# A change to a kernel

A Trainium2 kernel in raw Bass. Each change is traced through the code before it is run; then its result is given, and at the end why.

## The inputs

From the reference program:

~~~python
kernel_name = 'mk_xattn_seq_d4_seqx_r8_47b00c'
~~~

The reference program's inputs, by name, type and shape:

~~~text
x: float32 [16, 56, 256]
ctx_1024: float32 [16, 1500, 128]
pos_1xS: int32 [1, 56]
mask_BxS2_bk0: bool [16, 1500]
mask_BxS_ik0: int32 [16, 56]
L0_xattn_W_mem: float32 [256, 128]
L0_xattn_W_gate: float32 [256, 512]
L0_xattn_b_gate: float32 [256]
L0_xattn_norm_w: float32 [256]
L1_xattn_ln_q_g: float32 [256]
L1_xattn_ln_q_b: float32 [256]
L1_xattn_Wq: float32 [256, 1024]
L1_xattn_Wkv: float32 [128, 2048]
L1_xattn_Wo: float32 [1024, 256]
L1_xattn_attn_gate: float32 [1]
L1_xattn_ln_ff_g: float32 [256]
L1_xattn_ln_ff_b: float32 [256]
L1_xattn_W1: float32 [256, 1024]
L1_xattn_W2: float32 [1024, 256]
L1_xattn_ff_gate: float32 [1]
L2_xattn_ln_in_w: float32 [256]
L2_xattn_ln_post_attn_w: float32 [256]
L2_xattn_ln_post_cross_w: float32 [256]
L2_xattn_v_qkv: float32 [256, 768]
L2_xattn_l_qkv: float32 [256, 768]
L2_xattn_v_dense: float32 [256, 256]
L2_xattn_l_dense: float32 [256, 256]
L2_xattn_cq_w: float32 [256, 128]
L2_xattn_ckv_w: float32 [128, 256]
L2_xattn_cdense_w: float32 [128, 256]
L2_xattn_v_gate: float32 [256, 688]
L2_xattn_v_up: float32 [256, 688]
L2_xattn_v_down: float32 [688, 256]
L2_xattn_l_gate: float32 [256, 688]
L2_xattn_l_up: float32 [256, 688]
L2_xattn_l_down: float32 [688, 256]
L3_xattn_ln_q_g: float32 [256]
L3_xattn_ln_q_b: float32 [256]
L3_xattn_Wq: float32 [256, 1024]
L3_xattn_Wkv: float32 [128, 2048]
L3_xattn_Wo: float32 [1024, 256]
L3_xattn_attn_gate: float32 [1]
L3_xattn_ln_ff_g: float32 [256]
L3_xattn_ln_ff_b: float32 [256]
L3_xattn_W1: float32 [256, 1024]
L3_xattn_W2: float32 [1024, 256]
L3_xattn_ff_gate: float32 [1]
~~~

## The kernel

This version passes the check below. Parts that the changes do not touch are left out, as marked.

~~~python
import numpy as np
import concourse.bass as bass
from concourse import mybir
from concourse.alu_op_type import AluOpType as ALU
from contextlib import ExitStack
F32 = mybir.dt.float32
F32R = mybir.dt.float32r
BF16 = mybir.dt.bfloat16
U8 = mybir.dt.uint8
I32 = mybir.dt.int32
ACT = mybir.ActivationFunctionType
AX = mybir.AxisListType
B, S, D, C, KEYS = 16, 56, 256, 128, 1500
PAD = 64
NT = B * PAD // 128
HEADS = 16
HQ = HEADS * S
RT = HQ // 128
KP, KT = 125, 12
CH = 3
CHK = KEYS // CH
DH = 64
INNER = HEADS * DH
FF = 4 * D
HD2, CHD = 16, 8
II = 688
IT = [(i, min(128, II - i)) for i in range(0, II, 128)]
VECTORS = [f"L{l}_{n}" for l in (1, 3) for n in ("ln_q_g", "ln_q_b", "ln_ff_g", "ln_ff_b")] + [
    "L2_ln_in_w", "L2_ln_post_attn_w", "L2_ln_post_cross_w"]
BIG = 3.3895313892515355e38
HALF = B // 2
class Tally:
    def __init__(self, handle):
        self.handle, self.count = handle, 0
class Point:
    def __init__(self, tally, value, loop=None):
        self.tally, self.value, self.loop = tally, value, loop
class Loop:
    def __init__(self, trips, tallies):
        self.trips, self.at_start, self.per = trips, {s: s.count for s in tallies}, {}
    def close(self):
        for s, c in self.at_start.items():
            self.per[s] = s.count - c
            s.count += (self.trips - 1) * self.per[s]
class Queue:
    def __init__(self, tally, step):
        self.step = step
        self.items, self.stack, self.tally, self.held, self.loop = [], [], tally, [], None
        self.last = None
    def do(self, fn, *waits, tally=None, by=1, quiet=False, apart=False):
        waits = self.held + list(waits)
        self.held = []
        s = None if quiet else (tally or self.tally)
        if s:
            s.count += by
        self.items.append((fn, [w for w in waits if w], s, by, apart))
        p = Point(s, s.count, self.loop) if s else None
        if p:
            self.last = p
        return p
    def wait(self, *points):
        self.held += list(points)
def emit(eng, items, step):
    def write(items, it, loop):
        waited = {}
        for item in items:
            if isinstance(item[0], Loop):
# ... lines 68 to 70 left out
                continue
            fn, waits, s, by, apart = item
            need, on_register = {}, False
            for w in waits:
# ... lines 75 to 82 left out
            for (sig, per), value in need.items():
                if waited.get((sig, per), -1) >= value:
                    continue
                waited[(sig, per)] = value
                eng.wait_ge(sig.handle, it * per + value if per else value)
                on_register = on_register or (per and loop is not None)
            if on_register and apart:
# ... lines 90 to 96 left out
class Program:
    def __init__(self, nc, ctx):
        self.nc, self.ctx, self.tallies = nc, ctx, []
        self.pe, self.act, self.dve, self.pool, self.sp = (
            Queue(self.tally(n), self.tally(n + "_step")) for n in ("s_pe", "s_act", "s_dve", "s_pool", "s_sp"))
        self.queues = [self.pe, self.act, self.dve, self.pool, self.sp]
        self.psum = [ctx.enter_context(nc.psum_tensor(f"bank{i}", [128, 512], F32)) for i in range(8)]
        self.bank_free = [None] * 8
        self.next_bank = 0
    def tally(self, name):
        s = Tally(self.ctx.enter_context(self.nc.semaphore(name)))
        self.tallies.append(s)
        return s
    def sbuf(self, name, width, dt=F32, scope=None):
        return (scope or self.ctx).enter_context(self.nc.sbuf_tensor(name, [128, width], dt))[:, :]
    def join(self, *more):
        last = [q.last for q in self.queues[:4]]
        for q in self.queues[:4]:
            q.wait(*last, *more)
        return last
    def bank(self):
        i = self.next_bank
        self.next_bank = (i + 1) % 8
        return i, self.psum[i], self.bank_free[i]
    def open_loop(self, trips):
        loop = Loop(trips, self.tallies)
        for q in self.queues:
            q.stack.append(q.items)
            q.items, q.loop = [], loop
        return loop
    def close_loop(self, loop):
        loop.close()
        for q in self.queues:
            body, q.items = q.items, q.stack.pop()
            q.items.append((loop, body))
            q.loop = None
def view(ap, dims, **sizes):
    return ap.rearrange(dims, **sizes)
def build(nc, io, out):
    ctx = ExitStack()
    with ctx:
        p = Program(nc, ctx)
        pe, act, dve, pool, sp = p.queues
        X = p.sbuf("x_nat", NT * D).rearrange("p (t d) -> p t d", t=NT)
        QO_flat = p.sbuf("q_and_o", B * HQ)
        QO = QO_flat.rearrange("p (b r) -> p b r", b=B)
        kt_raw = p.sbuf("ctx_T", KEYS)
        kn_raw = p.sbuf("ctx_nat", KT * C)
        mask_raw = p.sbuf("mask_bytes", KEYS, U8)
        value_w = p.sbuf("value_weights", INNER)
        ident = p.sbuf("ident", 128)
        vecs = p.sbuf("vectors", 2 * len(VECTORS))
        gates = p.sbuf("gates", 4)
        mv = p.sbuf("stats", NT * 6).rearrange("p (t s) -> p t s", t=NT)
        mean_var = p.sbuf("mean_var", NT * 2).rearrange("p (t s) -> p t s", t=NT)
        st = p.sbuf("row_stats", 8 * NT).rearrange("p (a t) -> p a t", t=NT)
        expert = p.sbuf("expert", 2 * NT).rearrange("p (a t) -> p a t", t=NT)
        rope = p.sbuf("rope", 2 * HD2)
        causal = p.sbuf("causal", S)
        head8 = p.sbuf("head8", HEADS)
        head16 = p.sbuf("head16", 8)
        mx = p.sbuf("row_max", 2 * 8).rearrange("p (a c) -> p a c", a=2)
        self_st = p.sbuf("self_stats", 3 * 16).rearrange("p (k c) -> p k c", k=3)
        dense = ExitStack()
        XT = p.sbuf("x_T", 4 * B * PAD, scope=dense).rearrange("p (k n) -> p k n", k=4)
        A = p.sbuf("area", 12 * B * PAD, scope=dense)
        W = p.sbuf("weights", 10240, scope=dense)
        small = p.sbuf("small", 640, scope=dense)
        dense.close()
        l0_p_T = [A[:, i * 3072:(i + 1) * 3072].rearrange("p (k c) -> p k c", k=KT) for i in range(2)]
        l0_scores = [A[:, 6144 + i * KEYS:6144 + (i + 1) * KEYS] for i in range(2)]
        l0_zeros = A[:, 9144:9144 + KEYS]
        att = ExitStack()
        def parts(name, width):
            return [[p.sbuf(f"{name}_{part}{i}", width, F32R, scope=att) for i in range(2)]
                    for part in ("high", "low")]
        KTs, KNs, QSs = parts("keys_T", KEYS), parts("keys_nat", KT * C), parts("q_stage", 256)
        PTs = [[x.rearrange("p (k c) -> p k c", k=KT) for x in both] for both in parts("p_T", KT * 256)]
        SB = [p.sbuf(f"scores{i}", KEYS, scope=att) for i in range(2)]
        MB = [p.sbuf(f"mask{i}", KEYS, BF16, scope=att) for i in range(2)]
        att.close()
        s_const = p.tally("s_const")
        s_w = {n: p.tally(f"s_w_{n}") for n in ("l0", "l0b", "l1a", "l1b", "l2a", "l2b", "l3a", "l3b")}
        s_out = p.tally("s_out")
        def load(dst, src, sig, *waits):
            return sp.do(lambda e, it: e.dma_start(dst, src), *waits, tally=sig, by=16)
        def vec(name, k):
            c = 2 * VECTORS.index(name) + k
            return vecs[:, c:c + 1]
        L0W = W[:, 8192:10240]
        w_mem = L0W[:, 0:2 * C].rearrange("p (k c) -> p k c", k=2)
        w_memT = L0W[:, 256:512]
        w_gateT = L0W[:, 512:1536].rearrange("p (k n) -> p k n", k=4)
        b_gate = L0W[:, 1536:1792]
        norm_w = L0W[:, 1792:2048]
        x0T = XT[:, 0:2, :].rearrange("p k (b q) -> p k b q", b=B)
        load(w_mem, io["W_mem"].rearrange("(k p) c -> p k c", p=128), s_w["l0"])
        load(XT[:, 0:2, :], io["xT"], s_w["l0"])
        load(ident, io["ident"], s_w["l0"])
        def gated_names(l):
            return {n: f"L{l}_{n}" for n in ("ln_q_g", "ln_q_b", "ln_ff_g", "ln_ff_b")}
        ctx_rows = io["ctx"].rearrange("b (p k) c -> b p (k c)", p=KP)
        def memory_attention(tag, per_trip, units, groups, q_src, dest, kt_buf, kn_buf, copy_q, peel):
            nb, U, G = per_trip, len(units), len(groups)
            sp.wait(*[q.last for q in p.queues[:4]])
            trips = B // nb
            kt_sig = [p.tally(f"s_{tag}_kt{i}") for i in range(nb)]
            kn_sig = [p.tally(f"s_{tag}_kn{i}") for i in range(nb)]
            s_q = p.tally(f"s_{tag}_q")
            s_sc = p.tally(f"s_{tag}_scores")
            s_mx = p.tally(f"s_{tag}_max")
            s_ex = p.tally(f"s_{tag}_exp")
            s_nm = p.tally(f"s_{tag}_norm")
            s_rc = p.tally(f"s_{tag}_recip")
            s_nx = p.tally(f"s_{tag}_negmax")
            s_tr = p.tally(f"s_{tag}_transposed")
            s_ea = p.tally(f"s_{tag}_evac_act")
            s_ed = p.tally(f"s_{tag}_evac_dve")
            s_pv = p.tally(f"s_{tag}_sums")
            s_ov = p.tally(f"s_{tag}_o_out")
            group_of, col_of = {}, {}
            for g, (us, _, _) in enumerate(groups):
                for n, u in enumerate(us):
                    group_of[u], col_of[u] = g, 128 * n
            last_unit = {b: max(u for u in range(U) for x in units[u] if x[2] == b) for b in range(nb)}
            first_unit = {b: min(u for u in range(U) for x in units[u] if x[2] == b) for b in range(nb)}
            last_group = {b: max(g for g in range(G) for x in groups[g][2] if x[0] == b)
                          for b in range(nb)}
            rows_free = {b: groups[last_group[b]][1][-1] - U for b in range(nb)}
            def trip(depth, drain, carried, loop, index):
                now, missed, first = {}, set(), depth == 0
                def at(name, i):
                    if (name, i) in now:
                        return now[(name, i)]
                    if (name, i) in carried:
                        c = carried[(name, i)]
                        return Point(c.tally, c.value, loop) if loop else c
                    missed.add((name, i))
                    return None
                def loads(b):
                    def batch(it):
                        return index(it) * nb + b
                    scores_done = at("scores", last_unit[b] - U)
                    now[("kt", b)] = sp.do(
                        lambda e, it: e.dma_start(
                            kt_buf(b), io["ctxT"][bass.ds(batch(it), 1)].rearrange("o c k -> (o c) k")),
                        scores_done, tally=kt_sig[b], by=16, apart=True)
                def load_rows(b):
                    def batch(it):
                        return index(it) * nb + b
                    sums_done = at("sums", last_group[b] - G)
                    for lo, hi in ((0, 112), (112, KP)):
                        now[("kn", b)] = sp.do(
                            lambda e, it, lo=lo, hi=hi: e.dma_start(
                                kn_buf(b)[lo:hi, :],
                                ctx_rows[bass.ds(batch(it), 1), lo:hi, :]
                                .rearrange("o p n -> (o p) n")),
                            sums_done, tally=kn_sig[b], by=16, apart=True)
                def stage(b):
                    now[("q", b)] = pool.do(
                        lambda e, it: copy_q(e, b, index(it)),
                        at("scores", last_unit[b] - U), tally=s_q)
                def scores(u):
                    for c in range(CH):
                        for n, (row, m, b, q0) in enumerate(units[u]):
                            now[("scores", u)] = now[("scores%d" % c, u)] = pe.do(
                                lambda e, it, c=c, row=row, m=m, b=b, q0=q0: e.matmul(
                                    p.psum[c][row:row + m, 0:CHK], q_src(b)[:, q0:q0 + m],
                                    kt_buf(b)[:, c * CHK:(c + 1) * CHK], start=True, stop=True),
                                at("kt", b), at("q", b), at("max%d" % c, u - 1),
                                tally=s_sc)
                def maxima(u):
                    for c in range(CH):
                        now[("max", u)] = now[("max%d" % c, u)] = dve.do(
                            lambda e, it, c=c: e.tensor_tensor_reduce(
                                out=l0_scores[u % 2][:, c * CHK:(c + 1) * CHK], in0=p.psum[c][:, 0:CHK],
                                in1=l0_zeros[:, c * CHK:(c + 1) * CHK], scale=1.0, scalar=-BIG,
                                op0=ALU.add, op1=ALU.max, accum_out=mx[:, u % 2, c:c + 1]),
                            at("scores%d" % c, u),
                            at("transposed", u - 2), at("exp", u - 2), tally=s_mx, apart=True)
                    now[("negmax", u)] = dve.do(
                        lambda e, it: e.tensor_reduce(mx[:, u % 2, 3:4], mx[:, u % 2, 0:3], AX.X,
                                                      ALU.max, negate=True),
                        now[("max", u)], tally=s_nx)
                def exponentials(u):
                    now[("exp", u)] = act.do(
                        lambda e, it: e.activation(l0_scores[u % 2], l0_scores[u % 2], ACT.Exp,
                                                   bias=mx[:, u % 2, 3:4],
                                                   accum_out=mx[:, u % 2, 4:5]),
                        at("negmax", u), tally=s_ex)
                def normalise(u):
                    now[("recip", u)] = dve.do(
                        lambda e, it: e.reciprocal(mx[:, u % 2, 5:6], mx[:, u % 2, 4:5]),
                        at("exp", u), tally=s_rc)
                    now[("norm", u)] = dve.do(
                        lambda e, it: e.tensor_scalar(l0_scores[u % 2], l0_scores[u % 2], mx[:, u % 2, 5:6], None,
                                                      ALU.mult),
                        now[("recip", u)], tally=s_nm)
                def transposes(u):
                    for c in range(CH):
                        for k in range(4):
                            x = pe.do(
                                lambda e, it, c=c, k=k: e.transpose(
                                    p.psum[3 + c][0:KP, 128 * k:128 * k + 128],
                                    l0_scores[u % 2][:, (4 * c + k) * KP:(4 * c + k + 1) * KP], ident),
                                at("norm", u), at("evac%d" % c, u - 1),
                                tally=s_tr, quiet=(k < 3))
                        now[("transposed", u)] = now[("transposed%d" % c, u)] = x
                def evacuate(u, c):
                    g = group_of[u % U]
                    gi = g if u >= 0 else g - G
                    dst = l0_p_T[g % 2][0:KP, 4 * c:4 * c + 4, col_of[u % U]:col_of[u % U] + 128]
                    src = p.psum[3 + c][0:KP, :].rearrange("p (k r) -> p k r", k=4)
                    if c < 2:
                        fn, q, s = (lambda e, it: e.copy(dst, src)), act, s_ea
                    else:
                        fn, q, s = (lambda e, it: e.tensor_copy(dst, src)), dve, s_ed
                    now[("evac%d" % c, u)] = q.do(fn, at("transposed%d" % c, u), at("sums", gi - 2),
                                                  tally=s)
                def sums(g, part, parts):
                    us, _, work = groups[g % G]
                    todo = [(k, w) for w in work for k in range(KT)]
                    n = len(todo)
                    for i in range(n * part // parts, n * (part + 1) // parts):
                        k, (b, c0, width, o0) = todo[i]
                        bi, ui = b + (g // G) * nb, us[-1] + (g // G) * U
                        x = pe.do(
                            lambda e, it, k=k, b=b, c0=c0, width=width, o0=o0: e.matmul(
                                p.psum[6 + g % 2][:, o0:o0 + width], kn_buf(b)[0:KP, k * C:(k + 1) * C],
                                l0_p_T[g % 2][0:KP, k, c0:c0 + width], start=(k == 0), stop=(k == KT - 1)),
                            at("kn", bi), at("evac0", ui), at("evac1", ui), at("evac2", ui),
                            at("o_out", g - 2), tally=s_pv, quiet=(i < n - 1))
                    if part == parts - 1:
                        now[("sums", g)] = x
                def o_out(g):
                    work = groups[g % G][2]
                    width = max(o0 + w for _, _, w, o0 in work)
                    back = -(g // G)
                    now[("o_out", g)] = dve.do(
                        lambda e, it: e.tensor_copy(dest(g % G, index(it) - back),
                                                    p.psum[6 + g % 2][:, 0:width]),
                        at("sums", g), tally=s_ov)
                def in_slot(s):
                    for g, (_, slots, _) in enumerate(groups):
                        for n, x in enumerate(slots):
                            for back in range(min(depth, 2) + 1):
                                if x == s + back * U:
                                    yield g - back * G, n, len(slots)
                def out_in_slot(s):
                    for g, (_, slots, _) in enumerate(groups):
                        for back in range(min(depth, 2) + 1):
                            if slots[-1] + 1 == s + back * U:
                                yield g - back * G
                slots_here = max(x[1][-1] for x in groups) + 2 - U if drain else U
                if not drain:
                    for b in range(nb):
                        loads(b)
                        if first or rows_free[b] < 0:
                            load_rows(b)
                for s in range(slots_here):
                    if not drain:
                        for b in range(nb):
                            if first_unit[b] == s:
                                stage(b)
                        scores(s)
                        maxima(s)
                        exponentials(s)
                    for g, part, parts in in_slot(s):
                        if g < 0 or not drain:
                            sums(g, part, parts)
                    for b in range(nb):
                        if not (first or drain) and rows_free[b] == s:
                            load_rows(b)
                    for g in out_in_slot(s):
                        if g < 0 or not drain:
                            o_out(g)
                    if not drain:
                        normalise(s)
                    if (s == 0 and not first) or (s > 0 and not drain):
                        transposes(s - 1)
                        for c in range(CH):
                            evacuate(s - 1, c)
                return now, missed
            def shifted(now):
                size = {"q": nb, "kt": nb, "kn": nb, "sums": G, "o_out": G}
                return {(n, i - size.get(n, U)): v for (n, i), v in now.items()}
            carried = {}
            for j in range(peel):
                before = carried
                now, _ = trip(j, False, carried, None, lambda it, j=j: j)
                carried = {**{(n, i - {"q": nb, "kt": nb, "kn": nb, "sums": G,
                                       "o_out": G}.get(n, U)): v for (n, i), v in before.items()},
                           **shifted(now)}
            loop = p.open_loop(trips - peel)
            now, missed = trip(peel, False, carried, loop, lambda it: it + peel)
            p.close_loop(loop)
            after = shifted(now)
            for key, point in after.items():
                assert key not in missed, key
                if key in carried:
                    assert point.value == carried[key].value + loop.per[point.tally], key
            trip(trips, True, after, None, lambda it: trips)
            p.join()
        raw_free = {"kt": None, "kn": None, "mask": None}
        GROUPS = [[2 * g + n for n in range(2) if 2 * g + n < RT] for g in range((RT + 1) // 2)]
        NG = len(GROUPS)
        def cross_attention(tag, masked):
            nb, U, G, trips = 2, 2 * RT, 2 * NG, B // 2
            s_ktl, s_knl, s_ml = (p.tally(f"s_{tag}_{n}_loaded") for n in ("keysT", "keys", "mask"))
            s_kt, s_kn, s_mb, s_q = (p.tally(f"s_{tag}_{n}") for n in ("keysT", "keys", "mask", "q"))
            s_sc, s_mx, s_nx = (p.tally(f"s_{tag}_{n}") for n in ("scores", "max", "negmax"))
            s_ex, s_rc, s_nm = (p.tally(f"s_{tag}_{n}") for n in ("exp", "recip", "norm"))
            s_tr, s_eh, s_el = (p.tally(f"s_{tag}_{n}") for n in ("transposed", "high", "low"))
            s_pv, s_ov = (p.tally(f"s_{tag}_{n}") for n in ("sums", "o_out"))
            size = {"scores": U, "max": U, "negmax": U, "exp": U, "recip": U, "norm": U,
                    "transposed": U, "high": U, "low": U, "sums": G, "o_out": G, "q": G}
            slots_of = [[3 + u for u in us] for us in GROUPS]
            kn_slots = range(3, 3 + CH)
            def shifted(now):
                return {(n, i - size.get(n.rstrip("012"), nb)): v for (n, i), v in now.items()}
            def trip(carried, loop, index, kind):
                now, missed = {}, set()
                def at(name, i):
                    if (name, i) in now:
                        return now[(name, i)]
                    if (name, i) in carried:
                        c = carried[(name, i)]
                        return Point(c.tally, c.value, loop) if loop else c
                    missed.add((name, i))
                    return None
                def batch(it, v):
                    return bass.ds(index(it) * nb + v, 1)
                def load_kt(v):
                    now[("kt_raw", v)] = sp.do(
                        lambda e, it: e.dma_start(
                            kt_raw, io["ctxT"][batch(it, v)].rearrange("o c k -> (o c) k")),
                        at("kt2", v - 1), raw_free["kt"] if kind == "start" else None,
                        tally=s_ktl, by=16, apart=True)
                def load_kn(v):
                    for lo, hi in ((0, 112), (112, KP)):
                        now[("kn_raw", v)] = sp.do(
                            lambda e, it, lo=lo, hi=hi: e.dma_start(
                                kn_raw[lo:hi, :],
                                ctx_rows[batch(it, v), lo:hi, :].rearrange("o p n -> (o p) n")),
                            at("kn2", v - 1), raw_free["kn"] if kind == "start" else None,
                            tally=s_knl, by=16, apart=True)
                def load_mask(v):
                    if masked:
                        now[("mask_raw", v)] = sp.do(
                            lambda e, it: e.dma_start(
                                mask_raw, io["mask"][batch(it, v), :].to_broadcast([128, KEYS])),
                            at("mask", v - 1), raw_free["mask"] if kind == "start" else None,
                            tally=s_ml, by=16, apart=True)
                def cut(high, low, src, sig, *waits, moving=False):
                    if moving:
                        h = pool.do(lambda e, it: e.tensor_copy(high, src(it)), *waits, tally=sig)
                    else:
                        h = pool.do(lambda e, it: e.tensor_scalar(high, src(it), 1.0, 1.0,
                                                                  ALU.mult, ALU.mult),
                                    *waits, tally=sig, apart=True)
                    return pool.do(lambda e, it: e.tensor_tensor(
                        low, src(it), high.bitcast(F32), ALU.subtract), h, tally=sig, apart=True)
                def cut_kt(v, c):
                    cols = slice(c * CHK, (c + 1) * CHK)
                    now[("kt%d" % c, v)] = cut(
                        KTs[0][v % 2][:, cols], KTs[1][v % 2][:, cols], lambda it: kt_raw[:, cols], s_kt,
                        at("kt_raw", v), at("scores", (v - 1) * RT - 1))
                def cut_kn(v, c):
                    cols = slice(4 * c * C, 4 * (c + 1) * C)
                    now[("kn%d" % c, v)] = cut(
                        KNs[0][v % 2][0:KP, cols], KNs[1][v % 2][0:KP, cols],
                        lambda it: kn_raw[0:KP, cols], s_kn,
                        at("kn_raw", v), at("sums", (v - 1) * NG - 1))
                def cut_q(g):
                    v, us = g // NG, GROUPS[g % NG]
                    lo, n = 128 * us[0], 128 * len(us)
                    now[("q", g)] = cut(
                        QSs[0][g % 2][:, 0:n], QSs[1][g % 2][:, 0:n],
                        lambda it: QO[:, batch(it, v), lo:lo + n].rearrange("p o r -> p (o r)"), s_q,
                        at("scores", (g - 2) // NG * RT + GROUPS[(g - 2) % NG][-1]), moving=True)
                def bias(v):
                    if masked:
                        now[("mask", v)] = pool.do(
                            lambda e, it: e.tensor_scalar(MB[v % 2], mask_raw, -1.0, BIG,
                                                          ALU.add, ALU.mult),
                            at("mask_raw", v), at("max", (v - 1) * RT - 1), tally=s_mb, apart=True)
                def scores(u):
                    g, b = u // RT * NG + (u % RT) // 2, u // RT
                    lo = 128 * ((u % RT) % 2)
                    for c in range(CH):
                        cols = slice(c * CHK, (c + 1) * CHK)
                        for n, (i, j) in enumerate(((0, 0), (0, 1), (1, 0))):
                            x = pe.do(lambda e, it, c=c, i=i, j=j, n=n, cols=cols: e.matmul(
                                p.psum[c][:, 0:CHK], QSs[i][g % 2][:, lo:lo + 128], KTs[j][b][:, cols],
                                start=(n == 0), stop=(n == 2)),
                                at("kt%d" % c, b), at("q", g), at("max%d" % c, u - 1),
                                tally=s_sc, quiet=(n < 2))
                        now[("scores", u)] = now[("scores%d" % c, u)] = x
                def maxima(u):
                    b = u // RT
                    mb = MB[b] if masked else MB[0]
                    for c in range(CH):
                        now[("max", u)] = now[("max%d" % c, u)] = dve.do(
                            lambda e, it, c=c: e.tensor_tensor_reduce(
                                out=SB[u % 2][:, c * CHK:(c + 1) * CHK], in0=p.psum[c][:, 0:CHK],
                                in1=mb[:, c * CHK:(c + 1) * CHK], scale=1.0, scalar=-BIG,
                                op0=ALU.add, op1=ALU.max, accum_out=mx[:, u % 2, c:c + 1]),
                            at("scores%d" % c, u), at("mask", b if masked else 0),
                            at("transposed", u - 2), at("exp", u - 2), tally=s_mx, apart=True)
                    now[("negmax", u)] = dve.do(
                        lambda e, it: e.tensor_reduce(mx[:, u % 2, 3:4], mx[:, u % 2, 0:3], AX.X,
                                                      ALU.max, negate=True),
                        now[("max", u)], tally=s_nx)
                def exponentials(u):
                    now[("exp", u)] = act.do(
                        lambda e, it: e.activation(SB[u % 2], SB[u % 2], ACT.Exp,
                                                   bias=mx[:, u % 2, 3:4],
                                                   accum_out=mx[:, u % 2, 4:5]),
                        at("negmax", u), tally=s_ex)
                def normalise(u):
                    now[("recip", u)] = dve.do(
                        lambda e, it: e.reciprocal(mx[:, u % 2, 5:6], mx[:, u % 2, 4:5]),
                        at("exp", u), at("norm", u - 2), tally=s_rc)
                    now[("norm", u)] = act.do(
                        lambda e, it: e.activation(SB[u % 2], SB[u % 2], ACT.Copy,
                                                   scale=mx[:, u % 2, 5:6]),
                        now[("recip", u)], tally=s_nm)
                def transposes(u):
                    for c in range(CH):
                        for k in range(4):
                            x = pe.do(
                                lambda e, it, c=c, k=k: e.transpose(
                                    p.psum[3 + c][0:KP, 128 * k:128 * k + 128],
                                    SB[u % 2][:, (4 * c + k) * KP:(4 * c + k + 1) * KP], ident),
                                at("norm", u), at("low%d" % c, u - 1),
                                tally=s_tr, quiet=(k < 3))
                        now[("transposed", u)] = now[("transposed%d" % c, u)] = x
                def evacuate(u, c):
                    g = u // RT * NG + (u % RT) // 2
                    lo = 128 * ((u % RT) % 2)
                    high, low = (PTs[i][g % 2][0:KP, 4 * c:4 * c + 4, lo:lo + 128] for i in range(2))
                    src = p.psum[3 + c][0:KP, :].rearrange("p (k r) -> p k r", k=4)
                    h = act.do(lambda e, it: e.copy(high, src),
                               at("transposed%d" % c, u), at("sums", g - 2), tally=s_eh)
                    now[("low%d" % c, u)] = now[("low", u)] = dve.do(
                        lambda e, it: e.tensor_tensor(low, src, high.bitcast(F32), ALU.subtract),
                        h, tally=s_el)
                def sums(g, part, of):
                    us = GROUPS[g % NG]
                    b, width = g // NG, 128 * len(us)
                    last_u = b * RT + us[-1]
                    for k in range(KT * part // of, KT * (part + 1) // of):
                        cols = slice(k * C, (k + 1) * C)
                        for n, (i, j) in enumerate(((0, 0), (0, 1), (1, 0))):
                            stop = k == KT - 1 and n == 2
                            x = pe.do(
                                lambda e, it, k=k, i=i, j=j, n=n, cols=cols, stop=stop: e.matmul(
                                    p.psum[6 + g % 2][:, 0:width], KNs[i][b % 2][0:KP, cols],
                                    PTs[j][g % 2][0:KP, k, 0:width], start=(k == 0 and n == 0),
                                    stop=stop),
                                at("kn%d" % (k // 4), b), at("low", last_u), at("o_out", g - 2),
                                tally=s_pv, quiet=not stop)
                    if part == of - 1:
                        now[("sums", g)] = x
                def o_out(g):
                    us = GROUPS[g % NG]
                    lo, n = 128 * us[0], 128 * len(us)
                    now[("o_out", g)] = dve.do(
                        lambda e, it: e.tensor_copy(
                            QO[:, batch(it, g // NG), lo:lo + n].rearrange("p o r -> p (o r)"),
                            p.psum[6 + g % 2][:, 0:n]),
                        at("sums", g), tally=s_ov)
                if kind == "start":
                    load_kt(0), load_kn(0), load_mask(0)
                    if not masked:
                        now[("mask", 0)] = now[("mask", -nb)] = pool.do(
                            lambda e, it: e.memset(MB[0], 0.0), tally=s_mb)
                    cut_kt(0, 0), cut_q(0), bias(0), cut_kt(0, 1), cut_kt(0, 2)
                    load_kt(1), load_mask(1)
                    for c in range(CH):
                        cut_kn(0, c)
                    load_kn(1)
                    return now, missed
                first, last, drain = kind == "first", kind == "last", kind == "drain"
                work = {}
                for g in range(0 if first else -NG, 0 if drain else G):
                    ss = [g // NG * RT + x for x in slots_of[g % NG]]
                    for n, x in enumerate(ss):
                        if 0 <= x < (3 if drain else U):
                            work.setdefault(x, []).append((g, n, len(ss)))
                for s in range(3 if drain else U):
                    b, j = s // RT, s % RT
                    ahead = not drain and not (last and b == nb - 1)
                    ahead2 = not drain and not last
                    if not drain:
                        scores(s)
                        maxima(s)
                        exponentials(s)
                    for g, n, of in work.get(s, []):
                        sums(g, n, of)
                        if n == of - 1:
                            o_out(g)
                    if not drain:
                        if j % 2 == 0 and (ahead or j // 2 < NG - 1):
                            cut_q(b * NG + j // 2 + 1)
                        if j < CH and ahead:
                            cut_kt(b + 1, j)
                        if j in kn_slots and ahead:
                            cut_kn(b + 1, j - 3)
                        if j == RT - 1 and ahead:
                            bias(b + 1)
                        if ahead2 and j == CH - 1:
                            load_kt(b + 2)
                        if ahead2 and j == kn_slots[-1]:
                            load_kn(b + 2)
                        if ahead2 and j == RT - 1:
                            load_mask(b + 2)
                        normalise(s)
                    if (s > 0 and not drain) or (s == 0 and not first):
                        transposes(s - 1)
                        for c in range(CH):
                            evacuate(s - 1, c)
                return now, missed
            def whole(index, kind, carried):
                now, _ = trip(carried, None, index, kind)
                return {**shifted(carried), **shifted(now)}
            carried, _ = trip({}, None, lambda it: 0, "start")
            carried = whole(lambda it: 0, "first", carried)
            loop = p.open_loop(trips - 2)
            now, missed = trip(carried, loop, lambda it: it + 1, "more")
            p.close_loop(loop)
            after = shifted(now)
            for key, point in after.items():
                assert key not in missed, key
                if key in carried:
                    assert point.value == carried[key].value + loop.per[point.tally], key
            if not masked:
                after[("mask", 0)] = carried[("mask", -nb)]
            after = whole(lambda it: trips - 1, "last", after)
            raw_free["kt"], raw_free["kn"] = after[("kt2", -1)], after[("kn2", -1)]
            if masked:
                raw_free["mask"] = after[("mask", -1)]
            trip(after, None, lambda it: trips, "drain")
            p.join()
        turn = [0]
        def either(*engines):
            turn[0] += 1
            return (act, dve)[turn[0] % 2]
        def scale_out(dst, src, scale, *waits, q=None):
            q = q or either()
            if q is act:
                return act.do(lambda e, it: e.activation(dst, src, ACT.Copy, scale=scale), *waits)
            return dve.do(lambda e, it: e.tensor_scalar(dst, src, scale, None, ALU.mult), *waits)
        def product(steps, width, *waits, rows=128, row0=0, shape=None):
            i, bank, free = p.bank()
            for n, (lhsT, rhs) in enumerate(steps):
                o = bank[row0:row0 + rows, 0:width]
                x = pe.do(lambda e, it, lhsT=lhsT, rhs=rhs, o=o, n=n: e.matmul(
                    o, lhsT, rhs, start=(n == 0), stop=(n == len(steps) - 1)),
                    free, *waits, quiet=(n < len(steps) - 1))
            return i, bank, x
        def tokens(arr, k, half):
            return arr[:, k, :].rearrange("p (b q) -> p b q", b=B)[:, HALF * half:HALF * half + HALF, 0:S]
        def real(ap):
            return ap.rearrange("p (b q) -> p b q", q=S)
        def rstd(src, eps, scale, *waits):
            a = dve.do(lambda e, it: e.tensor_scalar(st[:, 0, :], src, scale, eps, ALU.mult, ALU.add),
                       *waits)
            r = act.do(lambda e, it: e.activation(st[:, 1, :], st[:, 0, :], ACT.Sqrt), a)
            return dve.do(lambda e, it: e.reciprocal(st[:, 2, :], st[:, 1, :]), r)
        XN = A[:, 8192:12288].rearrange("p (k t d) -> p k t d", k=2, t=NT)
        def transposed_norm(kind, g, bias, masked, *waits):
            if kind == "layer":
# ... lines 670 to 673 left out
                r = rstd(mean_var[:, :, 1], 1e-5, 1.0, done)
            else:
                for t in range(NT):
                    done = dve.do(lambda e, it, t=t: e.tensor_tensor_reduce(
                        out=XN[:, 1, t, :], in0=X[:, t, :], in1=X[:, t, :], scale=1.0, scalar=0.0,
                        op0=ALU.mult, op1=ALU.add, accum_out=st[:, 3, t:t + 1]), *waits)
                r = rstd(st[:, 3, :], 1e-6, 1.0 / D, done)
            if masked:
                for m in range(2):
                    r2 = dve.do(lambda e, it, m=m: e.tensor_tensor(
                        st[:, 4 + m, :], st[:, 2, :], expert[:, m, :], ALU.mult), r)
            n_k = 4 if masked else 2
            for m in range(2 if masked else 1):
                for t in range(NT):
                    if kind == "layer":
# ... lines 689 to 721 left out
        def pads(arr, k):
            return pool.do(lambda e, it: e.memset(
                arr.rearrange("p (x q) -> p x q", q=PAD)[:, 0:k * B, S:PAD], 0.0))
# ... lines 725 to 738 left out
        QS = W[:, 4096:4096 + 4 * PAD]
        def stage_q0(e, b, j):
            return e.tensor_copy(QS[:, b * PAD:(b + 1) * PAD],
                                 q0T[:, bass.ds(j * 4 + b, 1), :].rearrange("p o q -> p (o q)"))
        def dest0(g, j):
            return mcT.rearrange("p (t r) -> p t r", t=NT)[:, bass.ds(j * 2 + g, 1), :] \
                .rearrange("p o r -> p (o r)")
# ... lines 746 to 757 left out
        def w3(lo, k, n):
            return W[:, lo:lo + k * n].rearrange("p (k n) -> p k n", k=k)
        g_wq, g_wkT = w3(0, 2, INNER), w3(2048, 8, C)
        g_wo, g_w1, g_w2 = w3(4096, 8, D), w3(6144, 2, FF), w3(8192, 8, D)
        def load_gated_a(l, *waits):
            load(g_wq, io[f"L{l}_Wq"].rearrange("(k p) n -> p k n", p=128), s_w[f"l{l}a"], *waits)
            load(g_wkT, io[f"L{l}_WkT"].rearrange("(k p) n -> p k n", p=128), s_w[f"l{l}a"])
            load(value_w, io[f"L{l}_Wkv"][:, INNER:2 * INNER], s_w[f"l{l}a"])
        def load_gated_b(l, *waits):
            b = s_w[f"l{l}b"]
            load(g_wo, io[f"L{l}_Wo"].rearrange("(k p) n -> p k n", p=128), b, *waits)
            load(g_w1, io[f"L{l}_W1"].rearrange("(k p) n -> p k n", p=128), b)
            load(g_w2, io[f"L{l}_W2"].rearrange("(k p) n -> p k n", p=128), b)
# ... lines 771 to 806 left out
        def residual(t, bank, x, gate):
            if gate is None:
                return dve.do(lambda e, it: e.tensor_tensor(X[:, t, :], bank[:, 0:D], X[:, t, :],
                                                            ALU.add), x)
            return dve.do(lambda e, it: e.scalar_tensor_tensor(
                X[:, t, :], bank[:, 0:D], gates[:, gate:gate + 1], X[:, t, :], ALU.mult, ALU.add), x)
        def head_queries(q_dst, half, h):
            return QO[:, HALF * half:HALF * half + HALF, S * h:S * h + S]
# ... lines 815 to 908 left out
        i, bank, x = product([(onehot[0:S, :], table[0:S, :])], 2 * HD2, b2)
# ... lines 910 to 913 left out
        QKT = QO_flat[:, 0:4096].rearrange("p (k n) -> p k n", k=4)
        V = QO_flat[:, 4096:6144].rearrange("p (t d) -> p t d", t=NT)
        QB = QO_flat[:, 6144:8192].rearrange("p (b k h q) -> p b k h q", b=2, k=2, h=8)
        SS = QO_flat[:, 8192:9216].rearrange("p (j b q) -> p j b q", j=8, b=2)
        ST = QO_flat[:, 9216:10240].rearrange("p (j r) -> p j r", j=8)
        VS = QO_flat[:, 10240:10496]
# ... lines 920 to 925 left out
        before = [pe.last, dve.last, pool.last]
# ... lines 927 to 958 left out
        CN = A[:, 4096:6144].rearrange("p (t d) -> p t d", t=NT)
# ... lines 960 to 1031 left out
        WM = A[:, 1024:3072].rearrange("p (h c) -> p h c", h=HEADS)
# ... lines 1033 to 1057 left out
        CV = A[:, 0:HEADS * C].rearrange("p (h c) -> p h c", h=HEADS)
# ... lines 1059 to 1075 left out
        HT = A.rearrange("p (x n) -> p x n", x=12)
# ... lines 1077 to 1100 left out
        sp.do(None, done, quiet=True)
# ... lines 1102 to 1104 left out
                def run(eng, q=q):
                    emit(eng, q.items, q.step)
                {"sync": block.sync, "gpsimd": block.gpsimd, "scalar": block.scalar,
                 "tensor": block.tensor, "vector": block.vector}[name](run)
def natural(a):
    z = np.zeros((B, PAD) + a.shape[2:], a.dtype)
    z[:, :S] = a
    return np.ascontiguousarray(z.reshape(NT, 128, *a.shape[2:]).swapaxes(0, 1))
def kernel(**inputs):
# ... lines 1114 to 1158 left out
    io = {n: nc.dram_tensor(f"in_{n}", v.shape, mybir.dt.from_np(v.dtype), kind="ExternalInput").ap()
          for n, v in a.items()}
    out = nc.dram_tensor("out", (2, S, NT, D), F32, kind="ExternalOutput").ap()
# ... lines 1162 to 1166 left out
~~~

## The check

Each version is built for the chip and then run in the instruction-level simulator with its race detector on. The run must end, and the outputs must be finite and agree with the reference within bounds. A version can fail by a data race, a semaphore race, a deadlock, NaN or inf, wrong values, a read of memory that it has not written, or a refusal by the build. The simulator fills memory that was never written with NaN and refuses most reads of bytes that still belong to an earlier tile. The race detector takes semaphore waits and drains, with what follows from them, as order. Queue order serves between TensorE's matmuls and transposes, except in the row-tile case below; on another engine it does not order a compute instruction's write after an earlier compute instruction's read, whatever the distance. It also counts as data races, when nothing orders them, two engines on one PSUM bank and 32-partition quadrant, reads included; two matmuls from different row tiles of one tiling mode into one bank and quadrant; and two Pool instructions in which different Q7 cores both read or both write the same 16 partitions, the cores being counted from each operand's start partition. A wait on an engine's compute instruction covers its earlier compute instructions. Most reads of SBUF or PSUM bytes last written under another tensor's name are refused, padding included.

## Change 1, to the kernel above

~~~diff
--- before.py
+++ after.py
@@ -174,6 +174,9 @@
         PTs = [[x.rearrange("p (k c) -> p k c", k=KT) for x in both] for both in parts("p_T", KT * 256)]
         SB = [p.sbuf(f"scores{i}", KEYS, scope=att) for i in range(2)]
         MB = [p.sbuf(f"mask{i}", KEYS, BF16, scope=att) for i in range(2)]
+        diagonal = [p.sbuf(f"diagonal{i}", 128, scope=att) for i in range(2)]
+        inverse = [p.sbuf(f"inverse{i}", 256, scope=att) for i in range(2)]
+        ones = p.sbuf("ones", 128, scope=att)
         att.close()
         s_const = p.tally("s_const")
         s_w = {n: p.tally(f"s_w_{n}") for n in ("l0", "l0b", "l1a", "l1b", "l2a", "l2b", "l3a", "l3b")}
@@ -405,13 +408,16 @@
             s_ktl, s_knl, s_ml = (p.tally(f"s_{tag}_{n}_loaded") for n in ("keysT", "keys", "mask"))
             s_kt, s_kn, s_mb, s_q = (p.tally(f"s_{tag}_{n}") for n in ("keysT", "keys", "mask", "q"))
             s_sc, s_mx, s_nx = (p.tally(f"s_{tag}_{n}") for n in ("scores", "max", "negmax"))
-            s_ex, s_rc, s_nm = (p.tally(f"s_{tag}_{n}") for n in ("exp", "recip", "norm"))
+            s_ex, s_rc, s_dg = (p.tally(f"s_{tag}_{n}") for n in ("exp", "recip", "diagonal"))
             s_tr, s_eh, s_el = (p.tally(f"s_{tag}_{n}") for n in ("transposed", "high", "low"))
             s_pv, s_ov = (p.tally(f"s_{tag}_{n}") for n in ("sums", "o_out"))
-            size = {"scores": U, "max": U, "negmax": U, "exp": U, "recip": U, "norm": U,
+            s_sp, s_in = (p.tally(f"s_{tag}_{n}") for n in ("spread", "inverse"))
+            size = {"scores": U, "max": U, "negmax": U, "exp": U, "recip": U, "diagonal": U, "spread": G, "inverse": G,
                     "transposed": U, "high": U, "low": U, "sums": G, "o_out": G, "q": G}
             slots_of = [[3 + u for u in us] for us in GROUPS]
             kn_slots = range(3, 3 + CH)
+            def group_of(u):
+                return u // RT * NG + (u % RT) // 2
             def shifted(now):
                 return {(n, i - size.get(n.rstrip("012"), nb)): v for (n, i), v in now.items()}
             def trip(carried, loop, index, kind):
@@ -481,7 +487,7 @@
                                                           ALU.add, ALU.mult),
                             at("mask_raw", v), at("max", (v - 1) * RT - 1), tally=s_mb, apart=True)
                 def scores(u):
-                    g, b = u // RT * NG + (u % RT) // 2, u // RT
+                    g, b = group_of(u), u // RT
                     lo = 128 * ((u % RT) % 2)
                     for c in range(CH):
                         cols = slice(c * CHK, (c + 1) * CHK)
@@ -513,14 +519,27 @@
                                                    bias=mx[:, u % 2, 3:4],
                                                    accum_out=mx[:, u % 2, 4:5]),
                         at("negmax", u), tally=s_ex)
-                def normalise(u):
+                def reciprocals(u):
                     now[("recip", u)] = dve.do(
                         lambda e, it: e.reciprocal(mx[:, u % 2, 5:6], mx[:, u % 2, 4:5]),
-                        at("exp", u), at("norm", u - 2), tally=s_rc)
-                    now[("norm", u)] = act.do(
-                        lambda e, it: e.activation(SB[u % 2], SB[u % 2], ACT.Copy,
+                        at("exp", u), at("diagonal", u - 2), tally=s_rc)
+                    now[("diagonal", u)] = act.do(
+                        lambda e, it: e.activation(diagonal[u % 2], ident, ACT.Copy,
                                                    scale=mx[:, u % 2, 5:6]),
-                        now[("recip", u)], tally=s_nm)
+                        now[("recip", u)], at("spread", group_of(u - 2)), tally=s_dg)
+                def spread(g):
+                    us, bank = GROUPS[g % NG], p.psum[6 + g % 2]
+                    n = 128 * len(us)
+                    for i, u in enumerate(us):
+                        u += g // NG * RT
+                        x = pe.do(
+                            lambda e, it, i=i, u=u: e.matmul(
+                                bank[:, 128 * i:128 * i + 128], ones, diagonal[u % 2],
+                                start=True, stop=True),
+                            at("diagonal", u), at("o_out", g - 2), tally=s_sp)
+                    now[("spread", g)] = x
+                    now[("inverse", g)] = act.do(
+                        lambda e, it: e.copy(inverse[g % 2][:, 0:n], bank[:, 0:n]), x, tally=s_in)
                 def transposes(u):
                     for c in range(CH):
                         for k in range(4):
@@ -528,11 +547,11 @@
                                 lambda e, it, c=c, k=k: e.transpose(
                                     p.psum[3 + c][0:KP, 128 * k:128 * k + 128],
                                     SB[u % 2][:, (4 * c + k) * KP:(4 * c + k + 1) * KP], ident),
-                                at("norm", u), at("low%d" % c, u - 1),
+                                at("exp", u), at("low%d" % c, u - 1),
                                 tally=s_tr, quiet=(k < 3))
                         now[("transposed", u)] = now[("transposed%d" % c, u)] = x
                 def evacuate(u, c):
-                    g = u // RT * NG + (u % RT) // 2
+                    g = group_of(u)
                     lo = 128 * ((u % RT) % 2)
                     high, low = (PTs[i][g % 2][0:KP, 4 * c:4 * c + 4, lo:lo + 128] for i in range(2))
                     src = p.psum[3 + c][0:KP, :].rearrange("p (k r) -> p k r", k=4)
@@ -554,7 +573,7 @@
                                     p.psum[6 + g % 2][:, 0:width], KNs[i][b % 2][0:KP, cols],
                                     PTs[j][g % 2][0:KP, k, 0:width], start=(k == 0 and n == 0),
                                     stop=stop),
-                                at("kn%d" % (k // 4), b), at("low", last_u), at("o_out", g - 2),
+                                at("kn%d" % (k // 4), b), at("low", last_u), at("inverse", g),
                                 tally=s_pv, quiet=not stop)
                     if part == of - 1:
                         now[("sums", g)] = x
@@ -562,12 +581,13 @@
                     us = GROUPS[g % NG]
                     lo, n = 128 * us[0], 128 * len(us)
                     now[("o_out", g)] = dve.do(
-                        lambda e, it: e.tensor_copy(
+                        lambda e, it: e.tensor_tensor(
                             QO[:, batch(it, g // NG), lo:lo + n].rearrange("p o r -> p (o r)"),
-                            p.psum[6 + g % 2][:, 0:n]),
-                        at("sums", g), tally=s_ov)
+                            p.psum[6 + g % 2][:, 0:n], inverse[g % 2][:, 0:n], ALU.mult),
+                        at("sums", g), at("inverse", g), tally=s_ov, apart=True)
                 if kind == "start":
                     load_kt(0), load_kn(0), load_mask(0)
+                    now[("ones", 0)] = pool.do(lambda e, it: e.memset(ones, 1.0), tally=s_q)
                     if not masked:
                         now[("mask", 0)] = now[("mask", -nb)] = pool.do(
                             lambda e, it: e.memset(MB[0], 0.0), tally=s_mb)
@@ -588,14 +608,24 @@
                     b, j = s // RT, s % RT
                     ahead = not drain and not (last and b == nb - 1)
                     ahead2 = not drain and not last
-                    if not drain:
-                        scores(s)
-                        maxima(s)
-                        exponentials(s)
+                    before = s > 0 if first else s == 0 if drain else True
+                    if before:
+                        reciprocals(s - 1)
                     for g, n, of in work.get(s, []):
                         sums(g, n, of)
                         if n == of - 1:
                             o_out(g)
+                    if not drain:
+                        scores(s)
+                        maxima(s)
+                    if before:
+                        transposes(s - 1)
+                        for c in range(CH):
+                            evacuate(s - 1, c)
+                    if before and ((s - 1) % RT % 2 == 1 or (s - 1) % RT == RT - 1):
+                        spread(group_of(s - 1))
+                    if not drain:
+                        exponentials(s)
                     if not drain:
                         if j % 2 == 0 and (ahead or j // 2 < NG - 1):
                             cut_q(b * NG + j // 2 + 1)
@@ -611,11 +641,6 @@
                             load_kn(b + 2)
                         if ahead2 and j == RT - 1:
                             load_mask(b + 2)
-                        normalise(s)
-                    if (s > 0 and not drain) or (s == 0 and not first):
-                        transposes(s - 1)
-                        for c in range(CH):
-                            evacuate(s - 1, c)
                 return now, missed
             def whole(index, kind, carried):
                 now, _ = trip(carried, None, index, kind)
~~~

### Trace

1. Hunks in order.
 - Att scope: adds `diagonal` 2×128, `inverse` 2×256, `ones` 128, all fp32.
 - Tallies: `s_nm` becomes `s_dg`; `s_sp` and `s_in` are new. `size` gains diagonal U, spread G, inverse G. `group_of` is added.
 - `scores`: uses `group_of`.
 - `normalise` becomes `reciprocals` (mx column 5, `diagonal[u % 2]`), plus `spread` (banks 6/7, `inverse[g % 2]`).
 - `transposes`: waits exp, not norm.
 - `evacuate`: uses `group_of`.
 - `sums`: waits inverse(g), not o_out(g-2).
 - `o_out`: multiplies by inverse. Start: memset of `ones` on s_q.
 - Slot order: reciprocals(s-1), sums/o_out, scores, maxima, transposes(s-1), evacuate, spread, exponentials(s). The tail block goes.

2. Space in fp32 words. Persistent: 2048+14336+1500+1536+375+1024+128+22+4+48+16+64+16+32+56+16+8+16+48 = 21293, or 85172 B. Att before: keys 6000+6144, q 1024, p_T 12288, scores 3000, masks 1500 = 29956. The addition is 256+512+128 = 896, giving 30852 words or 123408 B. The total is 208580 B. The Trainium skill (SBUF) gives about 208 KiB usable, leaving about 4,200 B. About 45 tensors padded to 32 bytes cost under 1.4 KiB, so it fits as far as printed allocations show.

3. Overlap with the dense scope. Dense holds 4096+12288+10240+640 = 27264 words. The new tensors begin at 29956 words above the same base, so no printed dense tensor shares their bytes. `ones` and `diagonal` are written in full, `inverse` in columns 0:n, exactly those read.

4. Who orders `ones` before `spread`? No wait names it. The memset makes s_q 1; `cut_q(0)` raises it to 2 and 3. PE's scores(0) waits `at("q", g)` at 3, which cannot be reached without the memset, and spread(0) follows on PE. In a second call, `p.join()` from the first has put Pool behind the old PE reads. Being the first Pool instruction of the start, the memset also takes any held waits, and later Pool work sits behind them.

5. Is `ident` loaded before ACT reads it? ACT had not read it here. diagonal(0) waits recip, exp, negmax, then scores on PE. That PE work depends on layers whose left-out lines hold the direct wait on `s_w["l0"]`; memory attention already runs PE transposes with `ident`. The order reaches ACT through PE.

6. Slots. RT=7, NG=4, U=14, G=8.
 - Spread: g0 slot 2, g1 4, g2 6, g3 7, g4 9, g5 11, g6 13, g7 slot 0 of the next trip.
 - Sums: g0 3-4, g1 5-6, g2 7-8, g3 9, g4 10-11, g5 12-13, g6 14-15, g7 16. o_out comes at the last of each.
 - Spread(2) at 6 follows o_out(0) at 4; spread(3) at 7 follows o_out(1) at 6; spread(4) at 9 follows o_out(2) at 8; spread(5) at 11 follows o_out(3) at 9; spread(6) at 13 follows o_out(4) at 11; spread(7) at 14 follows o_out(5) at 13; the next spread(0) at 16 follows o_out(6) at 15. Each wait finds its point already issued.

7. Could a spread with `start=True` clear an open sum? The PSUM page of the Trainium skill says the flag clears bits over the whole bank in the written quadrants. During sums(2) in bank 6, spread(3) uses bank 7; during sums(4) in bank 6, spread(5) uses 7; during sums(5) in 7, spread(6) uses 6; during sums(6) in 6, spread(7) uses 7. No open group is hit. The second half of a spread clears bits of the first, not data. Then sums starts with its own `start`.

8. Bank 6/7 collisions. Spread waits o_out(g-2) (DVE read over). The ACT copy waits `x`, the second matmul. Sums waits inverse(g), so PE does not write during the ACT read. o_out waits sums and inverse. The removed o_out(g-2) wait in sums is carried by spread(g), earlier on PE. `inverse[g % 2]` is rewritten only behind spread(g), hence behind o_out(g-2)'s SBUF read.

9. `diagonal` reuse. diagonal(2), slot 3, waits spread(0), slot 2. diagonal(8), slot 9, waits spread(3), slot 7. diagonal(9), slot 10, waits spread(4), slot 9. diagonal(0) of the next trip waits spread(-2), slot 13. diagonal(1), s=2, waits spread(-1), issued at s=0. Negative index: `group_of(-1)` = -4+3 = -1; GROUPS[3]=[6], u = 6-7 = -1, buffer 1, the same as u=13.

10. `mx`. recip(u) overwrites column 5 after diagonal(u-2). exp(u) overwrites column 4 after negmax(u), which follows recip(u-2) on DVE and whose completion covers it. maxima(u) overwrites columns 0-2 after exp(u-2), which waited negmax(u-2). The covering waits close these columns.

11. SB. maxima(u) waits transposed(u-2), issued at slot u-1, and exp(u-2). Transposes now read after exp directly, and nothing else writes SB in place. PTs: evacuate(7) at slot 8 needs sums(2), issued earlier in slot 8; next-trip evacuate(0) at s=1 needs sums(-2), issued in s=1 before it. Banks 3-5 keep the `low` waits.

12. Does the order cycle? Slot 9: ACT has diagonal(8), high copies, inverse(4), exp(9). PE has sums(3), scores(9), transposes(8), spread(4). DVE has recip(8), o_out(3), maxima(9), low(8). recip(8) needs exp(8) of slot 8; diagonal(8) follows; sums(3) needs low(6) from slot 7; scores(9) needs max(8); transposes(8) need exp(8) and low(7); highs and lows follow; spread needs diagonals 7 and 8; inverse follows; exp(9) needs maxima(9), ahead of low(8) on DVE. Nothing looks forward. Pool's cuts wait on scores and sums of earlier slots.

13. Loop counts. First trip: spreads g0-g6 make 13 increments; a middle trip makes 1+13 = 14. Carried ("spread",-2) is 13 and after the loop 27 = 13+14, so the assertion holds. diagonal: 13 then 14. inverse: 7 then 8. Lookups spread(-2), diagonal(-3), diagonal(-2), o_out(-3) exist in carried; spread(-1) is made in the trip, so `missed` holds none of them. Drain does reciprocals(-1), transposes, spread(-1) at s=0, sums(-2) at 0-1, sums(-1) at 2. Each is once only.

14. Arithmetic and legality. ones.T @ diagonal gives 1/sum of column r on every partition, matching the [C, row] layout of banks 6/7. Exponentials are at most 1 and a row sum is at least 1, so unnormalised sums stay below 1500 times the keys. `tensor_tensor` has one PSUM and one SBUF input; the output slice is as before. `apart=True` acts in left-out lines of emit; `cut` already uses it on a register-addressed `tensor_tensor`. Three calls add six semaphores by the printed tallies.

15. Weighing: no fault was met. The riskiest new access is PE's read of `ones` without a named wait, closed by `at("q", g)` on the shared s_q; next come bank reuse, closed by `at("inverse", g)`, and the about 4,200 B of space. The forecast is that the version passes.

Verdict before the run: it passes the check (chance of passing: 90 in 100).

### Result

The version passed the check.

## Why change 1 passed

A near version failed with a data race:

~~~text
RaceCondition: Single-core race (core 0)
WRITE(p_T_high0) without proper synchronization with prior op READ(p_T_high0) which is PE instruction #741, but this WRITE is only synchronized with PE instructions through #734.
Prior Instruction I-5288 :  PE Matmult out=[dt.float32@bank6_set:[[512, 128], [1, 256]]] in=[dt.float32r@p_T_high0_set+1536:[[3072, 125], [1, 256]], dt.float32r@keys_nat_low0_set+768:[[1536, 125], [1, 128]]] start_tensor_calc=False stop_tensor_calc=False tile_size=(128, 128) tile_position=(0, 0) 
[cut]
~~~

From that version to this one:

~~~diff
--- before.py
+++ after.py
@@ -612,4 +612,8 @@
                     if before:
                         reciprocals(s - 1)
+                    for g, n, of in work.get(s, []):
+                        sums(g, n, of)
+                        if n == of - 1:
+                            o_out(g)
                     if not drain:
                         scores(s)
@@ -623,8 +627,4 @@
                     if not drain:
                         exponentials(s)
-                    for g, n, of in work.get(s, []):
-                        sums(g, n, of)
-                        if n == of - 1:
-                            o_out(g)
                     if not drain:
                         if j % 2 == 0 and (ahead or j // 2 < NG - 1):
~~~

The easiest place to break was the slot order. `evacuate(u, c)` writes `PTs[...][g % 2]` and is held off older readers by `at("sums", g - 2)` and, for matmuls issued on PE before the transposes, by `at("transposed%d" % c, u)`. `at` returns None for a point neither made in this trip nor carried, and then that wait does not exist.

By the printed slots, group 2 (units 4 and 5) is summed in slots 7 and 8, and `evacuate(7)`, group 4, also runs in slot 8 on the same buffers. In this version the loop `for g, n, of in work.get(s, []): sums(g, n, of)` stands before `transposes(s - 1)` and the evacuations. So `now[("sums", 2)]` exists, and the ACT copy waits for the final matmul; its wait on `transposed` covers that matmul too, since the transposes now follow it on PE. The same holds for `evacuate(0)` in slot 1 of a later trip, which needs `("sums", -2)`.

The near version had that loop after `exponentials(s)`, so both lookups gave None, and the `transposed` waits covered only PE work issued before those matmuls. Its message fits: a write of `p_T_high0` against a bank 6 matmul reading `p_T_high0` at +1536 and `keys_nat_low0` at +768. Both offsets mean k = 6, the first k of a second half with b even. Bank 6, width 256 and b even leave groups 0 and 2, and group 0's rewrite has its point, so this is group 2 in slot 8, overwritten by `evacuate(7)`. The write was ordered only through PE #734, not #741: the last transpose for c = 1 is followed by four transposes for c = 2 and then the three k = 6 matmuls, of which the third reads `keys_nat_low0`, seven instructions later. The deciding rule, from code and message, is that a reuse wait exists only if its point is recorded before the lookup, and that a wait on another PE point covers only PE work issued before that point.

On a chip. No chip run of this version is shown, and a pass in the simulator leaves that open.

The trace in hindsight. The forecast was right. Step 11 decided it: "evacuate(7) at slot 8 needs sums(2), issued earlier in slot 8" and the same for `sums(-2)` at s=1 are exactly the two orders the near version loses. The recount agrees: 208580 B and about 4,200 B left, 13 then 14 spread increments, 27 for the `spread` point after the loop.

Step 5 rested on left-out lines for the wait on the load of `ident`, step 14 on left-out `emit` for `apart=True` and on a guess for "Three calls". Step 2's total covers printed allocations only. The pass settles for the checker the space, the read of `ones`, the `ident` order and the reuse of banks 6 and 7. The trace ranked the `ones` read as riskiest, though it gave the `p_T` reuse its correct line.

To carry over. When blocks of a software-pipelined slot are reordered and waits are looked up from points recorded so far, check for each buffer rewrite that the last reader's point is made earlier in issue order, in a middle slot and across the trip boundary.
